# A change to a kernel

A Trainium2 kernel in Tile for eight cores. Each change is traced through the code before it is run; then its result is given, and at the end why.

## The inputs

From the reference program:

~~~python
kernel_name = 'mk_sandwich_d1_jaxref_r4_061a62'
~~~

The reference program's inputs, by name, type and shape, before any split over the cores:

~~~text
L0_attn_hidden_states: bfloat16 [2, 1024, 512]
L0_attn_w_qkv: bfloat16 [512, 1536]
L0_attn_b_qkv: bfloat16 [1536]
L0_attn_w_proj: bfloat16 [512, 512]
L0_attn_b_proj: bfloat16 [512]
L0_ffn_gate_w: bfloat16 [8, 512]
L0_ffn_w1: bfloat16 [8, 352, 512]
L0_ffn_w2: bfloat16 [8, 512, 352]
L0_ffn_w3: bfloat16 [8, 352, 512]
L0_ffn_sw1: bfloat16 [352, 512]
L0_ffn_sw2: bfloat16 [512, 352]
L0_ffn_sw3: bfloat16 [352, 512]
L0_ffn_expert_bias: bfloat16 [8]
~~~

## The kernel

This version passes the check below.

~~~python
import numpy as np
import concourse.bass as bass
from concourse import mybir
BF = mybir.dt.bfloat16
F32 = mybir.dt.float32
ACTF = mybir.ActivationFunctionType
ALU = mybir.AluOpType
G8 = [list(range(8))]
NH = 16
def input_shard_spec():
    s8 = ("core_a", "core_b", "hbm")
    return {
        "L0_ffn_w1": (s8, None, None),
        "L0_ffn_w2": (s8, None, None),
        "L0_ffn_w3": (s8, None, None),
        "L0_ffn_sw1": (s8, None),
        "L0_ffn_sw2": (s8, None),
        "L0_ffn_sw3": (s8, None),
    }
def _bf_pieces(v):
    import ml_dtypes
    v = v.astype(np.float32)
    out = []
    for _ in range(3):
        p = v.astype(ml_dtypes.bfloat16)
        out.append(p)
        v = v - p.astype(np.float32)
    return out
def _alibi_tables():
    import ml_dtypes
    S = 1024
    ka = np.zeros((4, 128, S), ml_dtypes.bfloat16)
    qa = np.zeros((4, 128, S), ml_dtypes.bfloat16)
    start = 2.0 ** (-0.5)
    for g in range(4):
        for i in range(4):
            slope = np.float64(np.float32(start * start ** (4 * g + i)))
            v = np.float32(32.0 * slope * np.arange(S))
            vq = np.float32(32.0 * slope * (np.arange(S) + 64))
            for j, (p, pq) in enumerate(zip(_bf_pieces(v), _bf_pieces(vq))):
                ka[g, 32 * i + j] = p
                qa[g, 32 * i + j] = 1.0
                ka[g, 32 * i + 3 + j] = 1.0
                qa[g, 32 * i + 3 + j] = -pq
    return ka, qa
def kernel(tc, ins, outs):
    import ml_dtypes
    nc = tc.nc
    x = ins["L0_attn_hidden_states"]
    out = outs[0]
    ka_np, qa_np = _alibi_tables()
    kqa_d = nc.inline_tensor(np.ascontiguousarray(np.stack([ka_np, qa_np], axis=2)), name="alibi_kq")
    ident_d = nc.inline_tensor(np.eye(128).astype(ml_dtypes.bfloat16), name="ident_c")
    from contextlib import ExitStack
    with ExitStack() as st:
        cp = st.enter_context(tc.sbuf_pool(name="const", bufs=1))
        wp = st.enter_context(tc.sbuf_pool(name="work", bufs=2))
        pp = st.enter_context(tc.psum_pool(name="ps", bufs=2))
        pid = nc.partition_id()
        b = pid // 4
        g = pid % 4
        xt = cp.tile([128, 8, 512], BF, name="xt")
        xf = x[:, :, :].rearrange("b s d -> (b s) d")
        def load_x(t0, n):
            nc.sync.dma_start(out=xt[:, t0:t0 + n, :],
                              in_=xf[bass.ds(b * 1024 + 128 * t0, 128 * n), :].rearrange("(t p) d -> p t d", p=128))
        load_x(0, 2)
        load_x(2, 2)
        ident = cp.tile([128, 128], BF, name="ident")
        nc.scalar.dma_start(out=ident[:], in_=ident_d[:, :])
        wq = cp.tile([128, 4, 3, 128], BF, name="wq")
        wqv = ins["L0_attn_w_qkv"][:, :].rearrange("(k p) (j c) -> p k j c", p=128, j=3)
        for j in range(3):
            nc.scalar.dma_start(out=wq[:, :, j, :], in_=wqv[:, :, j, bass.ds(g * 128, 128)])
        bqk = cp.tile([128, 2, 1], BF, name="bqk")
        bv = ins["L0_attn_b_qkv"][:].rearrange("(j c o) -> j c o", j=3, o=1)
        for j in range(2):
            nc.gpsimd.dma_start(out=bqk[:, j, :], in_=bv[j, bass.ds(g * 128, 128), :])
        bvb = cp.tile([128, 128], BF, name="bvb")
        nc.gpsimd.dma_start(out=bvb[:], in_=bv[2, bass.ds(g * 128, 128), :].rearrange("c o -> o c").to_broadcast([128, 128]))
        kqaug = cp.tile([128, 2, 1024], BF, name="kqaug")
        nc.sync.dma_start(out=kqaug[:], in_=kqa_d[:, :, :, :].rearrange("g p j s -> (g p) j s")[bass.ds(g * 128, 128), :, :])
        kaug = kqaug[:, 0, :]
        qaug = kqaug[:, 1, :]
        load_x(4, 4)
        w1n = cp.tile([128, 3, 512], BF, name="w1n")
        w3n = cp.tile([128, 3, 512], BF, name="w3n")
        for wn, nm in ((w1n, "L0_ffn_w1"), (w3n, "L0_ffn_w3")):
            nc.sync.dma_start(out=wn[:, 0:2, :], in_=ins[nm][0, 0:256, :].rearrange("(r p) d -> p r d", p=128))
            nc.sync.dma_start(out=wn[0:96, 2, :], in_=ins[nm][0, 256:352, :])
        s13n = cp.tile([44, 2, 512], BF, name="s13n")
        nc.sync.dma_start(out=s13n[:, 0, :], in_=ins["L0_ffn_sw1"][:, :])
        nc.sync.dma_start(out=s13n[:, 1, :], in_=ins["L0_ffn_sw3"][:, :])
        w2n = cp.tile([128, 4, 352], BF, name="w2n")
        nc.sync.dma_start(out=w2n[:], in_=ins["L0_ffn_w2"][0, :, :].rearrange("(r p) h -> p r h", p=128))
        s2n = cp.tile([64, 352], BF, name="s2n")
        nc.sync.dma_start(out=s2n[:], in_=ins["L0_ffn_sw2"][:, :])
        wpj = cp.tile([128, 4, 512], BF, name="wpj")
        nc.sync.dma_start(out=wpj[:], in_=ins["L0_attn_w_proj"][:, :].rearrange("(k p) c -> p k c", p=128))
        gn = cp.tile([8, 512], BF, name="gn")
        nc.sync.dma_start(out=gn[:], in_=ins["L0_ffn_gate_w"][:, :])
        bpj = cp.tile([128, 512], BF, name="bpj")
        nc.gpsimd.memset(bpj[:], 0.0)
        nc.sync.dma_start(out=bpj[0:1, :], in_=ins["L0_attn_b_proj"][:].rearrange("(o c) -> o c", o=1))
        ebias = cp.tile([128, 8], BF, name="ebias")
        nc.sync.dma_start(out=ebias[:], in_=ins["L0_ffn_expert_bias"][:].rearrange("(o c) -> o c", o=1).to_broadcast([128, 8]))
        xo = cp.tile([128, 2, 512], BF, name="xo")
        nc.sync.dma_start(out=xo[:], in_=x[:, bass.ds(pid * 128, 128), :].rearrange("b p d -> p b d"))
        maskc = cp.tile([128, 128], BF, name="maskc")
        nc.gpsimd.memset(maskc[:], 1.0)
        nc.gpsimd.affine_select(maskc[:], maskc[:], pattern=[[1, 128]], compare_op=ALU.is_ge, fill=0.0, base=0, channel_multiplier=-1)
        row0 = cp.tile([128, 128], BF, name="row0")
        nc.gpsimd.memset(row0[:], 0.0)
        nc.gpsimd.memset(row0[0:1, :], 1.0)
        mhalf = cp.tile([128, 8], F32, name="mhalf")
        nc.gpsimd.memset(mhalf[:], -0.5)
        V1 = cp.tile([128, 8, 4, 33], BF, name="V1")
        nc.gpsimd.memset(V1[:], 1.0)
        my2 = cp.tile([128, 3, 576], BF, name="my2")
        nc.gpsimd.memset(my2[:, 2, :], 0.0)
        def stats(src, mv):
            s6 = wp.tile([128, 6], F32, name="bn6", tag="bn6", bufs=3)
            nc.vector.bn_stats(s6[:], src)
            nc.vector.bn_aggr(mv, s6[:])
        def rstd(out_, var, n):
            ve = wp.tile([128, 2], F32, name="ve", bufs=4)
            nc.vector.tensor_scalar(ve[:, 0:n], var, 1e-5, None, ALU.add)
            nc.gpsimd.tensor_tensor(out_, ve[:, 0:n], mhalf[:, 0:n], ALU.pow)
        xT = cp.tile([128, 4, 1024], BF, name="xT")
        qT = cp.tile([128, 1024], BF, name="qT")
        kT = cp.tile([128, 1024], BF, name="kT")
        bqk32 = cp.tile([128, 2, 1], F32, name="bqk32")
        nc.vector.tensor_copy(bqk32[:], bqk[:])
        def front(c):
            for u in range(2):
                t0 = 4 * c + 2 * u
                mv = wp.tile([128, 2, 2], F32, name="mv1", bufs=4)
                for i in range(2):
                    stats(xt[:, t0 + i, :], mv[:, i, :])
                r = wp.tile([128, 2], F32, name="r1", bufs=4)
                rstd(r[:], mv[:, :, 1:2].rearrange("p a o -> p (a o)"), 2)
                for i in range(2):
                    t = t0 + i
                    xn = wp.tile([128, 512], BF, name="xn", bufs=3)
                    nc.vector.tensor_scalar(xn[:], xt[:, t, :], mv[:, i, 0:1], r[:, i:i + 1], ALU.subtract, ALU.mult)
                    pt = pp.tile([128, 4, 128], BF, name="pt", tag="ms")
                    for k in range(4):
                        nc.tensor.transpose(pt[:, k, :], xn[:, 128 * k:128 * k + 128], ident[:])
                    nc.scalar.copy(xT[:, :, 128 * t:128 * t + 128], pt[:])
            pq = pp.tile([128, 2, 512], F32, name="pq", tag="big")
            for j in range(2):
                for k in range(4):
                    nc.tensor.matmul(pq[:, j, :], wq[:, k, j, :], xT[:, k, 512 * c:512 * c + 512], start=(k == 0), stop=(k == 3))
            nc.vector.tensor_scalar(qT[:, 512 * c:512 * c + 512], pq[:, 0, :], bqk32[:, 0, :], None, ALU.add)
            if c == 0:
                nc.scalar.add(kT[:, 512 * c:512 * c + 512], pq[:, 1, :], bqk32[:, 1, :])
            else:
                nc.vector.tensor_scalar(kT[:, 512 * c:512 * c + 512], pq[:, 1, :], bqk32[:, 1, :], None, ALU.add)
            pv = pp.tile([128, 4, 128], F32, name="pvv", tag="ms")
            for tt in range(4):
                t = 4 * c + tt
                for k in range(4):
                    nc.tensor.matmul(pv[:, tt, :], xT[:, k, 128 * t:128 * t + 128], wq[:, k, 2, :], start=(k == 0), stop=(k == 3))
            nc.vector.tensor_tensor(V1[:, 4 * c:4 * c + 4, :, 0:32],
                                    pv[:].rearrange("p t (h d) -> p t h d", h=4),
                                    bvb[:].rearrange("p (o h d) -> p o h d", o=1, h=4).to_broadcast([128, 4, 4, 32]), ALU.add)
        attnT = cp.tile([128, 8, 128], BF, name="attnT")
        def attention(c):
            pvt = pp.tile([128, 2, 512], F32, name="pvt", tag="pv", bufs=1)
            for kb in range(4 * c + 4):
                off = max(0, kb - 4 * c) * 128
                PT = wp.tile([128, 4, 512], BF, name="PT", bufs=3)
                for hp in range(2):
                    sc = pp.tile([128, 2, 512], F32, name="sc", tag="big")
                    ks = slice(128 * kb, 128 * kb + 128)
                    qs = slice(512 * c + off, 512 * c + 512)
                    for kk, qq, first in ((kT, qT, True), (kaug, qaug, False)):
                        for i in range(2):
                            h = 2 * hp + i
                            hs = slice(32 * h, 32 * h + 32)
                            nc.tensor.matmul(sc[:, i, off:], kk[hs, ks], qq[hs, qs], start=first, stop=not first, tile_position=(32 * h, 0))
                    nc.scalar.activation(PT[:, 2 * hp:2 * hp + 2, off:], sc[:, :, off:], ACTF.Exp, scale=1.0 / 32)
                if kb >= 4 * c:
                    nc.vector.tensor_tensor(PT[:, :, off:off + 128], PT[:, :, off:off + 128],
                                            maskc[:].rearrange("p (o q) -> p o q", o=1).to_broadcast([128, 4, 128]), ALU.mult)
                for j in range(off // 128, 4):
                    qb = 4 * c + j
                    for h in range(4):
                        o0 = (j % 2) * 132 + h * 33
                        nc.tensor.matmul(pvt[:, j // 2, o0:o0 + 33], PT[:, h, 128 * j:128 * j + 128], V1[:, kb, h, :],
                                         start=(kb == 0 and j % 2 == 0 and h == 0), stop=(kb == qb), skip_group_check=True)
            for j in range(4):
                qb = 4 * c + j
                pj = pvt[:, j // 2, (j % 2) * 132:(j % 2) * 132 + 132].rearrange("p (h d) -> p h d", h=4)
                rc = wp.tile([128, 4, 1], F32, name="rc")
                nc.vector.reciprocal(rc[:], pj[:, :, 32:33])
                an = wp.tile([128, 4, 32], BF, name="an")
                nc.vector.tensor_tensor(an[:], pj[:, :, 0:32], rc[:].to_broadcast([128, 4, 32]), ALU.mult)
                pt = pp.tile([128, 128], BF, name="pta", tag="ms")
                nc.tensor.transpose(pt[:], an[:].rearrange("p h d -> p (h d)"), ident[:])
                nc.vector.tensor_copy(attnT[:, qb, :], pt[:])
        my13 = [cp.tile([128, 2, 792], BF, name=f"my13_{i}") for i in range(2)]
        def weights13():
            for a, wn in enumerate((w1n, w3n)):
                for r in range(3):
                    n = 128 if r < 2 else 96
                    pt = pp.tile([128, 4, 128], BF, name="pt", tag="ms")
                    for k in range(4):
                        nc.tensor.transpose(pt[:, k, 0:n], wn[0:n, r, 128 * k:128 * k + 128], ident[0:n, 0:n])
                    for i in range(2):
                        nc.vector.tensor_copy(my13[i][:, :, 352 * a + 128 * r:352 * a + 128 * r + n], pt[:, 2 * i:2 * i + 2, 0:n])
            pt = pp.tile([128, 2, 4, 44], BF, name="pts", tag="ms")
            for a in range(2):
                for k in range(4):
                    nc.tensor.transpose(pt[:, a, k, :], s13n[:, a, 128 * k:128 * k + 128], ident[0:44, 0:44])
            for i in range(2):
                nc.vector.tensor_copy(my13[i][:, :, 704:792].rearrange("p k (a c) -> p a k c", a=2), pt[:, :, 2 * i:2 * i + 2, :])
        def weights2():
            for d in range(5):
                pt = pp.tile([128, 4, 128], BF, name="pt", tag="ms")
                for h in range(3):
                    n = 128 if h < 2 else 96
                    if d < 4:
                        nc.tensor.transpose(pt[0:n, h, :], w2n[:, d, 128 * h:128 * h + n], ident[:])
                    else:
                        nc.tensor.transpose(pt[0:n, h, 0:64], s2n[:, 128 * h:128 * h + n], ident[0:64, 0:64])
                w = 128 if d < 4 else 64
                nc.vector.tensor_copy(my2[:, 0:2, 128 * d:128 * d + w], pt[:, 0:2, 0:w])
                nc.vector.tensor_copy(my2[0:96, 2, 128 * d:128 * d + w], pt[0:96, 2, 0:w])
        all13 = [cp.tile([128, 8, 2 * 792], BF, name=f"all13_{i}") for i in range(2)]
        all2 = cp.tile([128, 8, 3 * 576], BF, name="all2")
        def gather(dst, src, stream):
            with tc.collective(replica_groups=G8, shared_outs=[dst], sems=1, stream=stream) as cc:
                (recv,) = cc.sems
                inc = cc.remote_dma_broadcast_einops(dst, src, remote_sem=recv, repeat="R p f -> S p R f")
                cc.wait_inc(recv, inc, acquire=[dst])
        W13 = [a[:].rearrange("p e (k c) -> p e k c", k=2) for a in all13]
        W2 = all2[:].rearrange("p e (k c) -> p e k c", k=3)
        gT = cp.tile([128, 4, 8], BF, name="gT")
        front(0)
        weights13()
        for i in range(2):
            gather(all13[i][:], my13[i][:].rearrange("p a c -> p (a c)"), f"w13{i}")
        front(1)
        attention(0)
        weights2()
        gather(all2[:], my2[:].rearrange("p a c -> p (a c)"), "w2")
        attention(1)
        recvT = cp.tile([128, 8, 128], BF, name="recvT")
        with tc.collective(replica_groups=G8, shared_outs=[recvT[:]], sems=1, stream="attn") as cc:
            (recv,) = cc.sems
            inc = cc.remote_dma_broadcast_einops(recvT[:], attnT[:], remote_sem=recv, rearrange="R p (S s) c -> S p (R s) c", sizes={"s": 1})
            cc.wait_inc(recv, inc, acquire=[recvT[:]])
        pt = pp.tile([128, 4, 8], BF, name="ptg", tag="ms")
        for k in range(4):
            nc.tensor.transpose(pt[:, k, :], gn[:, 128 * k:128 * k + 128], ident[0:8, 0:8])
        nc.vector.tensor_copy(gT[:], pt[:])
        def ln_stats(src):
            mv = wp.tile([128, 2], F32, name="mvx", bufs=4)
            stats(src, mv[:])
            r = wp.tile([128, 1], F32, name="rx", bufs=4)
            rstd(r[:], mv[:, 1:2], 1)
            return mv, r
        po2 = pp.tile([128, 2, 512], F32, name="po2", tag="pv", bufs=1)
        x2 = cp.tile([128, 2, 512], BF, name="x2")
        fin = cp.tile([128, 2, 8, 512], BF, name="fin")
        for t in range(2):
            py = pp.tile([128, 512], F32, name="py", tag="ms")
            nc.tensor.matmul(py[:], row0[:], bpj[:], start=True, stop=False)
            for k in range(4):
                nc.tensor.matmul(py[:], recvT[:, 4 * t + k, :], wpj[:, k, :], start=False, stop=(k == 3))
            mv, r = ln_stats(py[:])
            x1 = wp.tile([128, 512], F32, name="x1")
            nc.vector.tensor_scalar(x1[:], py[:], mv[:, 0:1], r[:], ALU.subtract, ALU.mult)
            nc.vector.tensor_tensor(x1[:], x1[:], xo[:, t, :], ALU.add)
            mv, r = ln_stats(x1[:])
            hf = wp.tile([128, 512], F32, name="hf")
            nc.vector.tensor_scalar(hf[:], x1[:], mv[:, 0:1], r[:], ALU.subtract, ALU.mult)
            hh = wp.tile([128, 2, 512], BF, name="hh")
            nc.vector.tensor_copy(hh[:, 0, :], hf[:])
            nc.vector.tensor_tensor(hh[:, 1, :], hf[:], hh[:, 0, :], ALU.subtract)
            hT = wp.tile([128, 8, 128], BF, name="hT")
            pt = pp.tile([128, 8, 128], BF, name="pth", tag="ms")
            for k in range(8):
                nc.tensor.transpose(pt[:, k, :], hh[:, k // 4, 128 * (k % 4):128 * (k % 4) + 128], ident[:])
            nc.vector.tensor_copy(hT[:], pt[:])
            pl = pp.tile([128, 8], F32, name="pl", tag="ms")
            for k in range(8):
                nc.tensor.matmul(pl[:], hT[:, k, :], gT[:, k % 4, :], start=(k == 0), stop=(k == 7))
            sg = wp.tile([128, 8], F32, name="sg")
            nc.scalar.activation(sg[:], pl[:], ACTF.Tanh, scale=0.5)
            nc.vector.tensor_scalar(sg[:], sg[:], 0.5, 0.5, ALU.mult, ALU.add)
            sb = wp.tile([128, 8], F32, name="sb")
            nc.vector.tensor_tensor(sb[:], sg[:], ebias[:], ALU.add)
            m8 = wp.tile([128, 8], F32, name="m8")
            nc.vector.max(m8[:], sb[:])
            coef = wp.tile([128, 8], F32, name="coef")
            nc.vector.scalar_tensor_tensor(coef[:], sb[:], m8[:, 1:2], sg[:], ALU.is_ge, ALU.mult)
            po = po2[:, t, :]
            for e in range(9):
                pab = pp.tile([128, 2, 512], F32, name="pab", tag="big")
                for a in range(2):
                    for k in range(4):
                        if e < 8:
                            rhs = W13[k // 2][:, e, k % 2, 352 * a:352 * a + 352]
                        else:
                            rhs = W13[k // 2][:, :, k % 2, 704 + 44 * a:704 + 44 * a + 44]
                        nc.tensor.matmul(pab[:, a, 0:352], hT[:, k, :], rhs, start=(k == 0), stop=(k == 3))
                si = wp.tile([128, 352], BF, name="si")
                hd = wp.tile([128, 352], BF, name="hd")
                if e < 8:
                    nc.scalar.activation(si[:], pab[:, 0, 0:352], ACTF.Silu, scale=coef[:, e:e + 1])
                    nc.vector.scalar_tensor_tensor(hd[:], pab[:, 1, 0:352], coef[:, e:e + 1], si[:], ALU.mult, ALU.mult)
                else:
                    nc.scalar.activation(si[:], pab[:, 0, 0:352], ACTF.Silu)
                    nc.vector.tensor_tensor(hd[:], pab[:, 1, 0:352], si[:], ALU.mult)
                pt = pp.tile([128, 3, 128], BF, name="pthd", tag="ms")
                for m in range(3):
                    n = 128 if m < 2 else 96
                    nc.tensor.transpose(pt[0:n, m, :], hd[:, 128 * m:128 * m + n], ident[:])
                hdT = wp.tile([128, 3, 128], BF, name="hdT")
                nc.vector.tensor_copy(hdT[:, 0:2, :], pt[:, 0:2, :])
                nc.vector.tensor_copy(hdT[0:96, 2, :], pt[0:96, 2, :])
                for m in range(3):
                    n = 128 if m < 2 else 96
                    rhs = W2[0:n, e, m, 0:512] if e < 8 else W2[0:n, :, m, 512:576]
                    nc.tensor.matmul(po, hdT[0:n, m, :], rhs, start=(e == 0 and m == 0), stop=(e == 8 and m == 2))
            mv, r = ln_stats(po)
            xf2 = wp.tile([128, 512], F32, name="xf2")
            nc.vector.tensor_scalar(xf2[:], po, mv[:, 0:1], r[:], ALU.subtract, ALU.mult)
            nc.vector.tensor_tensor(x2[:, t, :], xf2[:], x1[:], ALU.add)
            gather(fin[:, t, :, :], x2[:, t, :], f"fin{t}")
            nc.sync.dma_start(out=out[t, :, :].rearrange("(s p) d -> p s d", p=128), in_=fin[:, t, :, :])
~~~

## The check

Each version is built for the chip and then run in the instruction-level simulator with its race detector on. The run must end, and the outputs must be finite and agree with the reference within bounds. A version can fail by a data race, a semaphore race, a deadlock, NaN or inf, wrong values, a read of memory that it has not written, or a refusal by the build. The simulator fills memory that was never written with NaN and refuses most reads of bytes that still belong to an earlier tile. Tile gives a tile its slot at its first write; tiles of one tag take their slots in the order in which the code first writes them, while other ready work may be reordered; a deadlock over slots is found when the kernel is built.

## Change 1, to the kernel above

~~~diff
--- before.py
+++ after.py
@@ -64,33 +64,36 @@
         def load_x(t0, n):
             nc.sync.dma_start(out=xt[:, t0:t0 + n, :],
                               in_=xf[bass.ds(b * 1024 + 128 * t0, 128 * n), :].rearrange("(t p) d -> p t d", p=128))
+        w1n = cp.tile([128, 3, 512], BF, name="w1n")
+        w3n = cp.tile([128, 3, 512], BF, name="w3n")
+        def load_w(wn, nm, eng):
+            eng.dma_start(out=wn[:, 0:2, :], in_=ins[nm][0, 0:256, :].rearrange("(r p) d -> p r d", p=128))
+            eng.dma_start(out=wn[0:96, 2, :], in_=ins[nm][0, 256:352, :])
+        ident = cp.tile([128, 128], BF, name="ident")
+        nc.scalar.dma_start(out=ident[:], in_=ident_d[:, :])
+        load_w(w1n, "L0_ffn_w1", nc.scalar)
         load_x(0, 2)
         load_x(2, 2)
-        ident = cp.tile([128, 128], BF, name="ident")
-        nc.scalar.dma_start(out=ident[:], in_=ident_d[:, :])
         wq = cp.tile([128, 4, 3, 128], BF, name="wq")
         wqv = ins["L0_attn_w_qkv"][:, :].rearrange("(k p) (j c) -> p k j c", p=128, j=3)
         for j in range(3):
-            nc.scalar.dma_start(out=wq[:, :, j, :], in_=wqv[:, :, j, bass.ds(g * 128, 128)])
+            nc.sync.dma_start(out=wq[:, :, j, :], in_=wqv[:, :, j, bass.ds(g * 128, 128)])
+        load_w(w3n, "L0_ffn_w3", nc.scalar)
+        s13n = cp.tile([44, 2, 512], BF, name="s13n")
+        nc.scalar.dma_start(out=s13n[:, 0, :], in_=ins["L0_ffn_sw1"][:, :])
+        nc.scalar.dma_start(out=s13n[:, 1, :], in_=ins["L0_ffn_sw3"][:, :])
         bqk = cp.tile([128, 2, 1], BF, name="bqk")
         bv = ins["L0_attn_b_qkv"][:].rearrange("(j c o) -> j c o", j=3, o=1)
         for j in range(2):
-            nc.gpsimd.dma_start(out=bqk[:, j, :], in_=bv[j, bass.ds(g * 128, 128), :])
+            nc.sync.dma_start(out=bqk[:, j, :], in_=bv[j, bass.ds(g * 128, 128), :])
         bvb = cp.tile([128, 128], BF, name="bvb")
-        nc.gpsimd.dma_start(out=bvb[:], in_=bv[2, bass.ds(g * 128, 128), :].rearrange("c o -> o c").to_broadcast([128, 128]))
+        nc.sync.dma_start(out=bvb[:], in_=bv[2, bass.ds(g * 128, 128), :].rearrange("c o -> o c").to_broadcast([128, 128]))
         kqaug = cp.tile([128, 2, 1024], BF, name="kqaug")
         nc.sync.dma_start(out=kqaug[:], in_=kqa_d[:, :, :, :].rearrange("g p j s -> (g p) j s")[bass.ds(g * 128, 128), :, :])
         kaug = kqaug[:, 0, :]
         qaug = kqaug[:, 1, :]
-        load_x(4, 4)
-        w1n = cp.tile([128, 3, 512], BF, name="w1n")
-        w3n = cp.tile([128, 3, 512], BF, name="w3n")
-        for wn, nm in ((w1n, "L0_ffn_w1"), (w3n, "L0_ffn_w3")):
-            nc.sync.dma_start(out=wn[:, 0:2, :], in_=ins[nm][0, 0:256, :].rearrange("(r p) d -> p r d", p=128))
-            nc.sync.dma_start(out=wn[0:96, 2, :], in_=ins[nm][0, 256:352, :])
-        s13n = cp.tile([44, 2, 512], BF, name="s13n")
-        nc.sync.dma_start(out=s13n[:, 0, :], in_=ins["L0_ffn_sw1"][:, :])
-        nc.sync.dma_start(out=s13n[:, 1, :], in_=ins["L0_ffn_sw3"][:, :])
+        load_x(4, 2)
+        load_x(6, 2)
         w2n = cp.tile([128, 4, 352], BF, name="w2n")
         nc.sync.dma_start(out=w2n[:], in_=ins["L0_ffn_w2"][0, :, :].rearrange("(r p) h -> p r h", p=128))
         s2n = cp.tile([64, 352], BF, name="s2n")
@@ -130,94 +133,87 @@
         qT = cp.tile([128, 1024], BF, name="qT")
         kT = cp.tile([128, 1024], BF, name="kT")
         bqk32 = cp.tile([128, 2, 1], F32, name="bqk32")
-        nc.vector.tensor_copy(bqk32[:], bqk[:])
         def front(c):
-            for u in range(2):
-                t0 = 4 * c + 2 * u
-                mv = wp.tile([128, 2, 2], F32, name="mv1", bufs=4)
-                for i in range(2):
-                    stats(xt[:, t0 + i, :], mv[:, i, :])
-                r = wp.tile([128, 2], F32, name="r1", bufs=4)
-                rstd(r[:], mv[:, :, 1:2].rearrange("p a o -> p (a o)"), 2)
-                for i in range(2):
-                    t = t0 + i
-                    xn = wp.tile([128, 512], BF, name="xn", bufs=3)
-                    nc.vector.tensor_scalar(xn[:], xt[:, t, :], mv[:, i, 0:1], r[:, i:i + 1], ALU.subtract, ALU.mult)
-                    pt = pp.tile([128, 4, 128], BF, name="pt", tag="ms")
-                    for k in range(4):
-                        nc.tensor.transpose(pt[:, k, :], xn[:, 128 * k:128 * k + 128], ident[:])
-                    nc.scalar.copy(xT[:, :, 128 * t:128 * t + 128], pt[:])
-            pq = pp.tile([128, 2, 512], F32, name="pq", tag="big")
+            t0 = 2 * c
+            mv = wp.tile([128, 2, 2], F32, name="mv1", bufs=4)
+            for i in range(2):
+                stats(xt[:, t0 + i, :], mv[:, i, :])
+            r = wp.tile([128, 2], F32, name="r1", bufs=4)
+            rstd(r[:], mv[:, :, 1:2].rearrange("p a o -> p (a o)"), 2)
+            pt = pp.tile([128, 2, 4, 128], BF, name="ptx", tag="big", bufs=3)
+            for i in range(2):
+                xn = wp.tile([128, 512], BF, name="xn", bufs=3)
+                nc.vector.tensor_scalar(xn[:], xt[:, t0 + i, :], mv[:, i, 0:1], r[:, i:i + 1], ALU.subtract, ALU.mult)
+                for k in range(4):
+                    nc.tensor.transpose(pt[:, i, k, :], xn[:, 128 * k:128 * k + 128], ident[:])
+            cs = slice(256 * c, 256 * c + 256)
+            dst = xT[:, :, cs].rearrange("p k (i q) -> p i k q", i=2)
+            if c < 2:
+                nc.scalar.copy(dst, pt[:])
+            else:
+                nc.vector.tensor_copy(dst, pt[:])
+            pq = pp.tile([128, 4, 256], F32, name="pq", tag="big", bufs=3)
             for j in range(2):
                 for k in range(4):
-                    nc.tensor.matmul(pq[:, j, :], wq[:, k, j, :], xT[:, k, 512 * c:512 * c + 512], start=(k == 0), stop=(k == 3))
-            nc.vector.tensor_scalar(qT[:, 512 * c:512 * c + 512], pq[:, 0, :], bqk32[:, 0, :], None, ALU.add)
+                    nc.tensor.matmul(pq[:, j, :], wq[:, k, j, :], xT[:, k, cs], start=(k == 0), stop=(k == 3))
+            for i in range(2):
+                for k in range(4):
+                    nc.tensor.matmul(pq[:, 2, 128 * i:128 * i + 128], xT[:, k, 128 * (t0 + i):128 * (t0 + i) + 128], wq[:, k, 2, :],
+                                     start=(k == 0), stop=(k == 3))
             if c == 0:
-                nc.scalar.add(kT[:, 512 * c:512 * c + 512], pq[:, 1, :], bqk32[:, 1, :])
-            else:
-                nc.vector.tensor_scalar(kT[:, 512 * c:512 * c + 512], pq[:, 1, :], bqk32[:, 1, :], None, ALU.add)
-            pv = pp.tile([128, 4, 128], F32, name="pvv", tag="ms")
-            for tt in range(4):
-                t = 4 * c + tt
-                for k in range(4):
-                    nc.tensor.matmul(pv[:, tt, :], xT[:, k, 128 * t:128 * t + 128], wq[:, k, 2, :], start=(k == 0), stop=(k == 3))
-            nc.vector.tensor_tensor(V1[:, 4 * c:4 * c + 4, :, 0:32],
-                                    pv[:].rearrange("p t (h d) -> p t h d", h=4),
-                                    bvb[:].rearrange("p (o h d) -> p o h d", o=1, h=4).to_broadcast([128, 4, 4, 32]), ALU.add)
+                nc.vector.tensor_copy(bqk32[:], bqk[:])
+            nc.vector.tensor_scalar(qT[:, cs], pq[:, 0, :], bqk32[:, 0, :], None, ALU.add)
+            nc.vector.tensor_scalar(kT[:, cs], pq[:, 1, :], bqk32[:, 1, :], None, ALU.add)
+            nc.vector.tensor_tensor(V1[:, t0:t0 + 2, :, 0:32],
+                                    pq[:, 2, :].rearrange("p (t h d) -> p t h d", t=2, h=4),
+                                    bvb[:].rearrange("p (o h d) -> p o h d", o=1, h=4).to_broadcast([128, 2, 4, 32]), ALU.add)
         attnT = cp.tile([128, 8, 128], BF, name="attnT")
         def attention(c):
-            pvt = pp.tile([128, 2, 512], F32, name="pvt", tag="pv", bufs=1)
-            for kb in range(4 * c + 4):
-                off = max(0, kb - 4 * c) * 128
-                PT = wp.tile([128, 4, 512], BF, name="PT", bufs=3)
-                for hp in range(2):
-                    sc = pp.tile([128, 2, 512], F32, name="sc", tag="big")
-                    ks = slice(128 * kb, 128 * kb + 128)
-                    qs = slice(512 * c + off, 512 * c + 512)
-                    for kk, qq, first in ((kT, qT, True), (kaug, qaug, False)):
-                        for i in range(2):
-                            h = 2 * hp + i
-                            hs = slice(32 * h, 32 * h + 32)
-                            nc.tensor.matmul(sc[:, i, off:], kk[hs, ks], qq[hs, qs], start=first, stop=not first, tile_position=(32 * h, 0))
-                    nc.scalar.activation(PT[:, 2 * hp:2 * hp + 2, off:], sc[:, :, off:], ACTF.Exp, scale=1.0 / 32)
-                if kb >= 4 * c:
+            pvt = pp.tile([128, 2, 4, 33], F32, name="pvt", tag="pv", bufs=1)
+            for kb in range(2 * c + 2):
+                off = max(0, kb - 2 * c) * 128
+                PT = wp.tile([128, 4, 256], BF, name="PT", bufs=4)
+                sc = pp.tile([128, 4, 256], F32, name="sc", tag="big", bufs=3)
+                ks = slice(128 * kb, 128 * kb + 128)
+                qs = slice(256 * c + off, 256 * c + 256)
+                for kk, qq, first in ((kT, qT, True), (kaug, qaug, False)):
+                    for h in range(4):
+                        hs = slice(32 * h, 32 * h + 32)
+                        nc.tensor.matmul(sc[:, h, off:], kk[hs, ks], qq[hs, qs], start=first and h % 2 == 0, stop=not first,
+                                         tile_position=(32 * h, 0), skip_group_check=True)
+                nc.scalar.activation(PT[:, :, off:], sc[:, :, off:], ACTF.Exp, scale=1.0 / 32)
+                if kb >= 2 * c:
                     nc.vector.tensor_tensor(PT[:, :, off:off + 128], PT[:, :, off:off + 128],
                                             maskc[:].rearrange("p (o q) -> p o q", o=1).to_broadcast([128, 4, 128]), ALU.mult)
-                for j in range(off // 128, 4):
-                    qb = 4 * c + j
+                for j in range(off // 128, 2):
                     for h in range(4):
-                        o0 = (j % 2) * 132 + h * 33
-                        nc.tensor.matmul(pvt[:, j // 2, o0:o0 + 33], PT[:, h, 128 * j:128 * j + 128], V1[:, kb, h, :],
-                                         start=(kb == 0 and j % 2 == 0 and h == 0), stop=(kb == qb), skip_group_check=True)
-            for j in range(4):
-                qb = 4 * c + j
-                pj = pvt[:, j // 2, (j % 2) * 132:(j % 2) * 132 + 132].rearrange("p (h d) -> p h d", h=4)
-                rc = wp.tile([128, 4, 1], F32, name="rc")
-                nc.vector.reciprocal(rc[:], pj[:, :, 32:33])
-                an = wp.tile([128, 4, 32], BF, name="an")
-                nc.vector.tensor_tensor(an[:], pj[:, :, 0:32], rc[:].to_broadcast([128, 4, 32]), ALU.mult)
-                pt = pp.tile([128, 128], BF, name="pta", tag="ms")
-                nc.tensor.transpose(pt[:], an[:].rearrange("p h d -> p (h d)"), ident[:])
-                nc.vector.tensor_copy(attnT[:, qb, :], pt[:])
-        my13 = [cp.tile([128, 2, 792], BF, name=f"my13_{i}") for i in range(2)]
-        def weights13():
-            for a, wn in enumerate((w1n, w3n)):
-                for r in range(3):
-                    n = 128 if r < 2 else 96
-                    pt = pp.tile([128, 4, 128], BF, name="pt", tag="ms")
-                    for k in range(4):
-                        nc.tensor.transpose(pt[:, k, 0:n], wn[0:n, r, 128 * k:128 * k + 128], ident[0:n, 0:n])
-                    for i in range(2):
-                        nc.vector.tensor_copy(my13[i][:, :, 352 * a + 128 * r:352 * a + 128 * r + n], pt[:, 2 * i:2 * i + 2, 0:n])
-            pt = pp.tile([128, 2, 4, 44], BF, name="pts", tag="ms")
-            for a in range(2):
+                        nc.tensor.matmul(pvt[:, j, h, :], PT[:, h, 128 * j:128 * j + 128], V1[:, kb, h, :],
+                                         start=(kb == 0 and j == 0 and h == 0), stop=(kb == 2 * c + j), skip_group_check=True)
+            rc = wp.tile([128, 2, 4, 1], F32, name="rc")
+            nc.vector.reciprocal(rc[:], pvt[:, :, :, 32:33])
+            an = wp.tile([128, 2, 4, 32], BF, name="an")
+            nc.vector.tensor_tensor(an[:], pvt[:, :, :, 0:32], rc[:].to_broadcast([128, 2, 4, 32]), ALU.mult)
+            pt = pp.tile([128, 2, 128], BF, name="pta", tag="ms", bufs=1)
+            for j in range(2):
+                nc.tensor.transpose(pt[:, j, :], an[:, j, :, :].rearrange("p h d -> p (h d)"), ident[:])
+            nc.vector.tensor_copy(attnT[:, 2 * c:2 * c + 2, :], pt[:])
+        my13 = cp.tile([128, 4, 792], BF, name="my13")
+        def weights13(a):
+            wn = (w1n, w3n)[a]
+            pt = pp.tile([128, 2, 4, 128], BF, name="ptw", tag="big", bufs=3)
+            for r in range(2):
                 for k in range(4):
-                    nc.tensor.transpose(pt[:, a, k, :], s13n[:, a, 128 * k:128 * k + 128], ident[0:44, 0:44])
-            for i in range(2):
-                nc.vector.tensor_copy(my13[i][:, :, 704:792].rearrange("p k (a c) -> p a k c", a=2), pt[:, :, 2 * i:2 * i + 2, :])
+                    nc.tensor.transpose(pt[:, r, k, :], wn[:, r, 128 * k:128 * k + 128], ident[:])
+            nc.scalar.copy(my13[:, :, 352 * a:352 * a + 256].rearrange("p k (r c) -> p r k c", r=2), pt[:])
+            pt = pp.tile([128, 4, 140], BF, name="ptw", tag="big", bufs=3)
+            for k in range(4):
+                nc.tensor.transpose(pt[:, k, 0:96], wn[0:96, 2, 128 * k:128 * k + 128], ident[0:96, 0:96])
+                nc.tensor.transpose(pt[:, k, 96:140], s13n[:, a, 128 * k:128 * k + 128], ident[0:44, 0:44])
+            nc.scalar.copy(my13[:, :, 352 * a + 256:352 * a + 352], pt[:, :, 0:96])
+            nc.scalar.copy(my13[:, :, 704 + 44 * a:704 + 44 * a + 44], pt[:, :, 96:140])
         def weights2():
             for d in range(5):
-                pt = pp.tile([128, 4, 128], BF, name="pt", tag="ms")
+                pt = pp.tile([128, 3, 128], BF, name="pt2", tag="ms", bufs=1)
                 for h in range(3):
                     n = 128 if h < 2 else 96
                     if d < 4:
@@ -237,21 +233,26 @@
         W13 = [a[:].rearrange("p e (k c) -> p e k c", k=2) for a in all13]
         W2 = all2[:].rearrange("p e (k c) -> p e k c", k=3)
         gT = cp.tile([128, 4, 8], BF, name="gT")
+        weights13(0)
         front(0)
-        weights13()
+        front(1)
+        weights13(1)
         for i in range(2):
-            gather(all13[i][:], my13[i][:].rearrange("p a c -> p (a c)"), f"w13{i}")
-        front(1)
+            gather(all13[i][:], my13[:, 2 * i:2 * i + 2, :].rearrange("p a c -> p (a c)"), f"w13{i}")
         attention(0)
+        front(2)
+        attention(1)
+        front(3)
+        attention(2)
         weights2()
-        gather(all2[:], my2[:].rearrange("p a c -> p (a c)"), "w2")
-        attention(1)
+        attention(3)
         recvT = cp.tile([128, 8, 128], BF, name="recvT")
         with tc.collective(replica_groups=G8, shared_outs=[recvT[:]], sems=1, stream="attn") as cc:
             (recv,) = cc.sems
             inc = cc.remote_dma_broadcast_einops(recvT[:], attnT[:], remote_sem=recv, rearrange="R p (S s) c -> S p (R s) c", sizes={"s": 1})
             cc.wait_inc(recv, inc, acquire=[recvT[:]])
-        pt = pp.tile([128, 4, 8], BF, name="ptg", tag="ms")
+        gather(all2[:], my2[:].rearrange("p a c -> p (a c)"), "w2")
+        pt = pp.tile([128, 4, 8], BF, name="ptg", tag="ms", bufs=1)
         for k in range(4):
             nc.tensor.transpose(pt[:, k, :], gn[:, 128 * k:128 * k + 128], ident[0:8, 0:8])
         nc.vector.tensor_copy(gT[:], pt[:])
@@ -261,11 +262,10 @@
             r = wp.tile([128, 1], F32, name="rx", bufs=4)
             rstd(r[:], mv[:, 1:2], 1)
             return mv, r
-        po2 = pp.tile([128, 2, 512], F32, name="po2", tag="pv", bufs=1)
         x2 = cp.tile([128, 2, 512], BF, name="x2")
         fin = cp.tile([128, 2, 8, 512], BF, name="fin")
         for t in range(2):
-            py = pp.tile([128, 512], F32, name="py", tag="ms")
+            py = pp.tile([128, 512], F32, name="py", tag="ms", bufs=1)
             nc.tensor.matmul(py[:], row0[:], bpj[:], start=True, stop=False)
             for k in range(4):
                 nc.tensor.matmul(py[:], recvT[:, 4 * t + k, :], wpj[:, k, :], start=False, stop=(k == 3))
@@ -280,11 +280,11 @@
             nc.vector.tensor_copy(hh[:, 0, :], hf[:])
             nc.vector.tensor_tensor(hh[:, 1, :], hf[:], hh[:, 0, :], ALU.subtract)
             hT = wp.tile([128, 8, 128], BF, name="hT")
-            pt = pp.tile([128, 8, 128], BF, name="pth", tag="ms")
+            pt = pp.tile([128, 8, 128], BF, name="pth", tag="ms", bufs=1)
             for k in range(8):
                 nc.tensor.transpose(pt[:, k, :], hh[:, k // 4, 128 * (k % 4):128 * (k % 4) + 128], ident[:])
             nc.vector.tensor_copy(hT[:], pt[:])
-            pl = pp.tile([128, 8], F32, name="pl", tag="ms")
+            pl = pp.tile([128, 8], F32, name="pl", tag="ms", bufs=1)
             for k in range(8):
                 nc.tensor.matmul(pl[:], hT[:, k, :], gT[:, k % 4, :], start=(k == 0), stop=(k == 7))
             sg = wp.tile([128, 8], F32, name="sg")
@@ -296,9 +296,9 @@
             nc.vector.max(m8[:], sb[:])
             coef = wp.tile([128, 8], F32, name="coef")
             nc.vector.scalar_tensor_tensor(coef[:], sb[:], m8[:, 1:2], sg[:], ALU.is_ge, ALU.mult)
-            po = po2[:, t, :]
+            po = pp.tile([128, 512], F32, name="po", tag="pv", bufs=1)
             for e in range(9):
-                pab = pp.tile([128, 2, 512], F32, name="pab", tag="big")
+                pab = pp.tile([128, 2, 512], F32, name="pab", tag="big", bufs=3)
                 for a in range(2):
                     for k in range(4):
                         if e < 8:
@@ -314,7 +314,7 @@
                 else:
                     nc.scalar.activation(si[:], pab[:, 0, 0:352], ACTF.Silu)
                     nc.vector.tensor_tensor(hd[:], pab[:, 1, 0:352], si[:], ALU.mult)
-                pt = pp.tile([128, 3, 128], BF, name="pthd", tag="ms")
+                pt = pp.tile([128, 3, 128], BF, name="pthd", tag="ms", bufs=1)
                 for m in range(3):
                     n = 128 if m < 2 else 96
                     nc.tensor.transpose(pt[0:n, m, :], hd[:, 128 * m:128 * m + n], ident[:])
@@ -324,10 +324,10 @@
                 for m in range(3):
                     n = 128 if m < 2 else 96
                     rhs = W2[0:n, e, m, 0:512] if e < 8 else W2[0:n, :, m, 512:576]
-                    nc.tensor.matmul(po, hdT[0:n, m, :], rhs, start=(e == 0 and m == 0), stop=(e == 8 and m == 2))
-            mv, r = ln_stats(po)
+                    nc.tensor.matmul(po[:], hdT[0:n, m, :], rhs, start=(e == 0 and m == 0), stop=(e == 8 and m == 2))
+            mv, r = ln_stats(po[:])
             xf2 = wp.tile([128, 512], F32, name="xf2")
-            nc.vector.tensor_scalar(xf2[:], po, mv[:, 0:1], r[:], ALU.subtract, ALU.mult)
+            nc.vector.tensor_scalar(xf2[:], po[:], mv[:, 0:1], r[:], ALU.subtract, ALU.mult)
             nc.vector.tensor_tensor(x2[:, t, :], xf2[:], x1[:], ALU.add)
             gather(fin[:, t, :, :], x2[:, t, :], f"fin{t}")
             nc.sync.dma_start(out=out[t, :, :].rearrange("(s p) d -> p s d", p=128), in_=fin[:, t, :, :])
~~~

### Trace

1. Hunks, in order.
 - Loads: w1n/w3n/s13n move to the scalar queue; wq, bqk and bvb move to sync; load_x(4,4) splits in two.
 - `front(c)`: now four calls of two 128-row blocks; `ptx` and `pq` take tag "big" with bufs=3; bqk32 is filled at c == 0.
 - `attention(c)`: four calls of 256 queries; `sc` becomes [128, 4, 256] F32 for all four heads; `pvt` becomes [128, 2, 4, 33]; PT is [128, 4, 256] with bufs=4.
 - `weights13(a)`: one my13 of [128, 4, 792], with "big" PSUM tiles.
 - Call order: the w2 gather goes after the attn collective.
 - Tail: tag "ms" gets bufs=1; po2 is replaced by `po` per t, tag "pv".

2. Loads. Does every consumer still have a writer under the same name? w1n and w3n: `load_w` fills 0:2 and 0:96 of index 2. s13n: both a rows. xt: 0-1, 2-3, 4-5, 6-7. wq j=0..2, bqk j=0,1, bvb: all filled. None of these DMAs casts, accumulates or transposes, so by the Trainium skill's DMA page (DMA: Bandwidth & Descriptors) the SP and ACT queues may carry them. Tile orders each consumer behind its DMA. `nc.vector.tensor_copy(bqk32[:], bqk[:])` runs at c == 0 before the q and k adds. Nothing is missing.

3. PSUM space. "big": largest tile is 4*256*4 = 4096 bytes, 2 banks, 3 slots: 6 banks. "ms": largest is 2048 bytes (py, pth), 1 slot: 1 bank. "pv": pvt is 264*4 = 1056 bytes and po is 2048, 1 slot: 1 bank. Total 8 of 8. Every tile() on these tags names the new bufs, including ptg, pl and pthd. It fits exactly.

4. `front`. c=0: t0=0, cs=0:256. ptx holds 2*4*128 bf16 = 2048 bytes, one bank, and all of it is written before the copy. `dst` as "p k i q -> p i k q" matches ptx's [p, i, k, q]. c=1: cs=256:512; c=3: t0=6, cs=768:1024. In pq, indices 0 and 1 share the first bank and index 2 lies in the second. Does j=1's start spoil j=0? It clears bits, not data, and j=0's group ended at k=3, so its values stay. The two V groups of 128 columns are likewise sequential. Index 3 is never written and never read. The contraction uses all 128 rows, so no row tiling occurs here. Closed.

5. `weights13`. First ptw: [r, k, 128] against my13 columns 352a..352a+255 split (r c); the shapes agree. Second: 96 columns from wn[0:96, 2] plus 44 from s13n; starts are 280k and 280k+192 bytes, all multiples of 4, with even counts, so the word pairing of 2-byte transposes is harmless. a=1 ends at 704 and 792. my13[:, 2i:2i+2, :] is contiguous per partition, 1584 elements, matching all13. Both halves precede the gathers.

6. Attention indices. c=0, kb=0: off=0, mask on 0:128, j=0,1. kb=1: off=128, mask on 128:256, j=1 only. c=2, kb=3: off=0, no mask. c=3, kb=7: off=128, j=1, stop at 2c+1=7. PT columns below off are not consumed. V1 rows 0..2c+1 and kT up to 256(c+1) come from front(0..c), each called earlier. pvt: the one start, at kb=0, j=0, h=0, clears the bank; the other seven slices find clear bits and overwrite, then accumulate. All V1 operands span 128 partitions, so these matmuls use the whole array. Values are right.

7. `sc` layout. Head h occupies bytes 1024h to 1024h+1023: h=0 and h=1 lie in the first bank, h=2 and h=3 in the second. First the bits: `start=first and h % 2 == 0`. h=0 clears the first bank and writes its columns; h=1 has no start and overwrites on clear bits; h=2 and h=3 do the same in the second bank; the four kaug matmuls then add. Issued in order, the sums are right, also for off=128.

8. Is issue order enough between these matmuls? Each has `tile_position=(32 * h, 0)` with K=32 operands kk[hs, ks]: row tiles 0, 32, 64, 96, output on 128 partitions. h=0 in row tile 0 writes the first bank, and h=1 in row tile 32 writes the same bank and the same four quadrants directly after. The Trainium skill's TensorE page (TensorE: Matmul & The Clock Gate) says matmuls in distinct row groups run concurrently, starting about 4 ns apart, while 256 columns take over 100 ns; their streams overlap. Its PSUM page (PSUM — Partial Sum Buffer) states that different row tiles may not access one bank at the same time, that software must order them, and that such writes raise a collision at 4 or more columns.

9. Does anything in the printed code order them? Between h=0 and h=1 of the kT pass there is no instruction of another engine and no wait. Tile gives two TensorE instructions queue order only, which is not enough across row tiles. `skip_group_check=True` relaxes only the accumulation group check. The previous tile was [128, 2, 512] with `sc[:, i, off:]`: each i had its own 2048-byte bank, so one bank took one row tile, and kT then kaug of one head were the same row tile. The new packing removes that separation. The conflict arises at the first kb of attention(0) (h=0 against h=1, then h=2 against h=3) and again in every kaug pass, including off=128, where 128 columns are written.

10. Slots. "ms" with one slot: each pta, pt2, ptg, py, pth, pl and pthd is drained by a vector operation that does not wait on a later "ms" tile. pthd's readers write hdT, free of PSUM. py is read through x1, before pth is written. "pv": pvt is drained into an, before the next pvt; po of t=0 is drained by xf2. "big": pab, sc, pq, ptx and ptw each have readers depending on no later "big" tile. No cycle.

11. Moved gather. my2 is written in full by weights2 and the memset; all2 is first read in the expert loop, after the acquire. All cores run the same order attn, w2, fin. The operands of reciprocal and of both tensor_tensor calls have one PSUM tensor input each. Nothing further.

12. Weighing. Layout, bits, slots and data flow hold. One fault remains: the score matmuls of two row tiles write one PSUM bank with nothing ordering them, present in every attention block whatever the schedule. A checker without row-tile concurrency would see right numbers, which is the path to a pass. The forecast is a PSUM bank conflict at the first pair of score matmuls, reported as a race.

Verdict before the run: it fails with a data race (chance of passing: 27 in 100).

### Result

The version failed with a data race.

~~~text
concourse.bass_interp.WorkerRaceCondition: Worker process crashed during simulation: 1 (exit code 1), 2 (exit code 1), 3 (exit code 1), 4 (exit code 1), 5 (exit code 1), 7 (exit code 1), 8 (exit code 1)
Worker 1 raised bass_rust.PsumBankConflict: PSUM bank conflict (core 0): PE WRITE(sc_319) and the earlier PE WRITE(sc_319) both use PSUM bank 2, partitions 0-31, and nothing orders them: the earlier instruction is PE instruction #162 and engine PE is only synchronized with PE instructions through #128. PSUM collision: two Tensor Engine matmuls from different row tiles (stationary operands at SBUF partitions 0 and 32, tiling mode 32x128) write the same PSUM bank quadrant (partitions 0-127 and 0-127) without ordering. The PE array runs different row tiles of one tiling mode concurrently; on trn2 [cut]
Prior Instruction I-320 :  PE Matmult wait:S[DVE_88]>=34 out=[dt.float32@sc_319_set:[[1024, 128], [1, 256]]] in=[dt.bfloat16@qT_165_set:[[1024, 32], [1, 256]], dt.bfloat16@kT_166_set:[[1024, 32], [1, 128]]] start_tensor_calc=True stop_tensor_calc=False tile_size=(32, 128) tile_position=(0, 0) ldweights=False  layer=timed_kernel
Current Instruction I-321 :  PE Matmult out=[dt.float32@sc_319_set+256:[[1024, 128], [1, 256]]] in=[dt.bfloat16@qT_165_set+32768:[[1024, 32], [1, 256]], dt.bfloat16@kT_166_set+32768:[[1024, 32], [1, 128]]] start_tensor_calc=False stop_tensor_calc=False tile_size=(32, 128) tile_position=(32, 0) ldweights=False  layer=timed_kernel
Prior Instruction Traceback:
File "kernel.py", line 242, in kernel
attention(0)
File "kernel.py", line 182, in attention
nc.tensor.matmul(sc[:, h, off:], kk[hs, ks], qq[hs, qs], start=first and h % 2 == 0, stop=not first,
~~~

## Trying a fix

Steps 8 and 9 found it: I-320 and I-321 are heads 0 and 1 of `sc_319`, row tiles 0 and 32, unordered in PSUM bank 2. The message is cut. Here each concurrent row tile gets its own bank, so two heads fill one two-bank slot; no other printed place pairs row tiles.

~~~diff
--- before.py
+++ after.py
@@ -174,13 +174,14 @@
                 off = max(0, kb - 2 * c) * 128
                 PT = wp.tile([128, 4, 256], BF, name="PT", bufs=4)
-                sc = pp.tile([128, 4, 256], F32, name="sc", tag="big", bufs=3)
                 ks = slice(128 * kb, 128 * kb + 128)
                 qs = slice(256 * c + off, 256 * c + 256)
-                for kk, qq, first in ((kT, qT, True), (kaug, qaug, False)):
-                    for h in range(4):
-                        hs = slice(32 * h, 32 * h + 32)
-                        nc.tensor.matmul(sc[:, h, off:], kk[hs, ks], qq[hs, qs], start=first and h % 2 == 0, stop=not first,
-                                         tile_position=(32 * h, 0), skip_group_check=True)
-                nc.scalar.activation(PT[:, :, off:], sc[:, :, off:], ACTF.Exp, scale=1.0 / 32)
+                for hp in range(2):
+                    sc = pp.tile([128, 2, 512], F32, name="sc", tag="big", bufs=3)
+                    for kk, qq, first in ((kT, qT, True), (kaug, qaug, False)):
+                        for i in range(2):
+                            h = 2 * hp + i
+                            hs = slice(32 * h, 32 * h + 32)
+                            nc.tensor.matmul(sc[:, i, off:256], kk[hs, ks], qq[hs, qs], start=first, stop=not first, tile_position=(32 * h, 0))
+                    nc.scalar.activation(PT[:, 2 * hp:2 * hp + 2, off:], sc[:, :, off:256], ACTF.Exp, scale=1.0 / 32)
                 if kb >= 2 * c:
                     nc.vector.tensor_tensor(PT[:, :, off:off + 128], PT[:, :, off:off + 128],
~~~

Each head now has its own 2048-byte bank, written only by its own row tile; the two passes of one head share that row tile and keep queue order. The next tile in a slot waits for the exp that reads it. `sc` stays at 4096 bytes, so PSUM remains at 8 banks, and columns 256 to 511 are neither written nor read. The remaining risk is a later fault in the reordered collectives or the single-slot tail, which the stopped run may have hidden. Chance of passing: 86 in 100.

The patched version passed the check.

The run confirms that one bank per head of a tile removes the conflict, and that the reordered collectives and the single-slot tail pass this check too; the patched version was not run on a chip. The patch cures the fault and adds no wait between the two row tiles. It gives up the four-head `sc` tile and its single exp: each `kb` again takes two tiles and two exps. The rest of change 1 stays.

## Why change 1 failed

The deciding rule is in the message and on the Trainium skill's PSUM page: matmuls of different row tiles of one tiling mode may not write one PSUM bank quadrant with nothing ordering them. Before the change `sc` was [128, 2, 512], which gave each of a tile's two heads a bank of its own.

The fault is real on a chip too: the PSUM page reports error 1004 for such writes at 4 or more columns, and each matmul of the reported pair writes 256.

The trace in hindsight. Steps 8 and 9 decided it. Step 10 is false in "each pta, pt2, ptg, py, pth, pl and pthd is drained by a vector operation": `pl` is read by `nc.scalar.activation(sg[:], pl[:], ACTF.Tanh, scale=0.5)`. The slot order still holds, since that read needs no later "ms" tile. Step 11's "both tensor_tensor calls" is loose: the changed `front` and `attention` hold three, and the mask multiply on `PT` reads no PSUM at all. None has more than one PSUM input, so the conclusion stands. The first result settles that the checker models row-tile concurrency and that queue order did not count here. Its printed message reports only the first pair; it says nothing of heads 2 and 3 or of the `kaug` pass. The patched version separates those as well.

To carry over. When a change packs matmul outputs that had a PSUM bank each into a shared bank, check that matmuls of different row tiles (`tile_position` rows) of one tiling mode do not write the same 32-partition quadrant of that bank with nothing ordering them.
